# A change to a kernel

A Trainium2 kernel in raw Bass. Each change is traced through the code before it is run; then its result is given, and at the end why.

## The inputs

From the reference program:

~~~python
kernel_name = 'mk_gnn_preln_d1_gnn_r32_c66ab1'
~~~

The reference program's inputs, by name, type and shape:

~~~text
x: float32 [3125, 128]
src: int32 [53125]
dst: int32 [53125]
edge_attr_10: float32 [53125, 10]
edge_attr_4: float32 [53125, 4]
node_vec1: float32 [3125, 1]
L0_gnn_W_sc0: float32 [32, 32]
L0_gnn_W_sc1: float32 [32, 32]
L0_gnn_W_l10: float32 [32, 32]
L0_gnn_W_l11: float32 [32, 32]
L0_gnn_W_l20: float32 [64, 32]
L0_gnn_W_l21: float32 [64, 32]
L0_gnn_W_fc1: float32 [10, 100]
L0_gnn_W_fc2: float32 [100, 128]
~~~

## The kernel

This version passes the check below.

~~~python
import math
from contextlib import ExitStack
import concourse.bass as bass
from concourse import mybir
P = 128
NODES, FEAT, MUL = 3125, 128, 32
EDGES, BASIS, HID = 53125, 10, 100
CHUNKS = -(-NODES // P)
NP = CHUNKS * P
TQ = 4
QE = TQ * P
QUADS = -(-EDGES // QE)
BODY = 8
SLOTS = 8
EARLY = 4
TURNS = QUADS // BODY
TILES = QUADS * TQ
LEAD = 3
SLOTS_C = CHUNKS + LEAD
FLUSH_AT = (1, 4)
PAIRS = SLOTS_C // 2
FIRST_PAIR = LEAD // 2
WIN = 42
NK = 4
DIR = NK - 1
SUMS = slice((DIR - 1) * WIN, 2 * DIR * WIN)
AHEAD = 7
AGG_CUTS = (0, 24, 50, 76, 94)
LN_EPS = 1e-5
LEN_CUTS = (0, 2, 6, 10)
STD_AT = 3
WARM = 12
WARM_END = 1
ROUND_UP = 0.51
assert QUADS % BODY == 0 and SLOTS == BODY and EARLY < AHEAD < SLOTS
assert SLOTS_C == 2 * PAIRS and PAIRS > TURNS
C_SELF = math.sin(math.pi / 8) / math.sqrt(MUL)
C_AGG = (math.cos(math.pi / 8) / math.sqrt(2 * MUL) / math.sqrt(16.0)
         / math.sqrt(HID) / math.sqrt(MUL))
C_DOT = C_AGG / math.sqrt(3.0)
C_FC1 = 1.0 / math.sqrt(BASIS)
BATCHES = [(0, 4), (4, 8), (12, 13)]
GROUPS = [(c, min(4, CHUNKS - c)) for c in range(0, CHUNKS, 4)]
COLS = CHUNKS + EARLY * TQ
COL_BATCHES = BATCHES + [(CHUNKS + q * TQ, TQ) for q in range(EARLY)]
COL_GROUPS = GROUPS + [(CHUNKS + q * TQ, TQ) for q in range(EARLY)]
assert (len(GROUPS) - 2) % 3 == 2
BATCH_OF = [next(i for i, (b, m) in enumerate(COL_BATCHES) if b <= c < b + m) for c, _ in COL_GROUPS]
W_IN, W_SELF, W_AGG, W_DOT = 0, 128, 256, 384
W_COLS = W_DOT + 3 * 64
C_IDENT, C_NODE_W = 0, 128
C_FIRST = C_NODE_W + W_SELF
C_IOTA = C_NODE_W + W_COLS
C_DUE = C_IOTA + WIN
C_ATTR = C_DUE + QUADS
C_FC2 = C_ATTR + SLOTS_C
C_COLS = C_FC2 + P
def edge_conv_program(nc, x, consts, fc1_w, src_idx, dst_tiles, dst_quads,
                      edge_at, lengths, y_table, out):
    f32, i32 = mybir.dt.float32, mybir.dt.int32
    ALU = mybir.AluOpType
    ACT = mybir.ActivationFunctionType
    AX = mybir.AxisListType
    ctx = ExitStack()
    with ctx:
        def sb(name, shape, dt=f32):
            return ctx.enter_context(nc.sbuf_tensor(name, shape, dt))
        def pb(name):
            return ctx.enter_context(nc.psum_tensor(name, [P, 512], f32))
        def sem(name):
            return ctx.enter_context(nc.semaphore(name))
        out_sb = sb("out_sb", [P, SLOTS_C, FEAT])
        x_sb = out_sb[:, LEAD:, :]
        c_sb = sb("c_sb", [P, C_COLS])
        w_sb = c_sb[:, C_NODE_W:C_NODE_W + W_COLS]
        attr_all = c_sb[:, C_ATTR:C_ATTR + SLOTS_C]
        attr_sb = attr_all[:, LEAD:]
        fc2_sb = c_sb[0:HID, C_FC2:C_FC2 + P]
        stats = sb("stats", [P, COLS, 6])
        m_neg = sb("m_neg", [P, COLS])
        m_diff = sb("m_diff", [P, COLS])
        v_sum = sb("v_sum", [P, COLS])
        m_sq = sb("m_sq", [P, COLS])
        var = sb("var", [P, COLS])
        std = sb("std", [P, COLS])
        rstd = sb("rstd", [P, COLS])
        y_scale = sb("y_scale", [P, COLS])
        xn = sb("xn", [P, CHUNKS, FEAT])
        h_t = sb("h_t", [P, CHUNKS, P])
        y_sb = xn
        ones = sb("ones", [P, P])
        fc1_sb = sb("fc1_sb", [BODY * BASIS, BODY, HID])
        len_sb = sb("len_sb", [BODY * BASIS, (TURNS + 1) * QE])
        idx_sb = sb("idx_sb", [P, TILES + AHEAD * TQ], i32)
        idx_now = sb("idx_now", [P, SLOTS, TQ], i32)
        dst_sb = sb("dst_sb", [P, TILES + TQ], i32)
        dst_rel = sb("dst_rel", [P, TILES + TQ])
        ea_sb = sb("ea_sb", [P, TILES + TQ, NK])
        dq_sb = sb("dq_sb", [QUADS, QE], i32)
        q_min = sb("q_min", [QUADS, 1])
        q_max = sb("q_max", [QUADS, 1])
        q_span = sb("q_span", [QUADS, 1])
        diag = sb("diag", [QUADS, 2, QUADS])
        base_row = sb("base_row", [1, 1 + QUADS], i32)
        span_top = sb("span_top", [P, 1])
        rounds_sb = sb("rounds_sb", [P, 1], i32)
        slack = sb("slack", [P, QUADS])
        slack_min = sb("slack_min", [P, 1])
        one_round = sb("one_round", [P, 1])
        complete = sb("complete", [P, 1])
        again = sb("again", [P, 1], i32)
        h_sb = sb("h_sb", [HID, 2, QE])
        y_src = sb("y_src", [P, SLOTS, TQ, FEAT + 1])
        prod = sb("prod", [P, 2, TQ, 2, FEAT])
        sel = sb("sel", [P, 2, TQ, NK, WIN])
        agg = sb("agg", [P, NK, SLOTS_C * P])
        blank = sb("blank", [P, 1, 1])
        stage_sb = sb("stage_sb", [P, NK, 2, P])
        fc1_ps = [pb(f"fc1_ps{i}") for i in range(2)]
        w_ps = [pb(f"w_ps{i}") for i in range(2)]
        agg_ps = [pb(f"agg_ps{i}") for i in range(2)]
        win_ps = pb("win_ps")
        flush_ps = [pb("flush_ps"), win_ps]
        y_ps = w_ps + agg_ps
        self_ps = [flush_ps[0], win_ps, agg_ps[1]]
        s_x = [sem(f"s_x{i}") for i in range(len(BATCHES))]
        s_first = sem("s_first")
        s_const = sem("s_const")
        s_fc = sem("s_fc")
        s_idx = sem("s_idx")
        s_dst = sem("s_dst")
        s_dq = sem("s_dq")
        s_ea = sem("s_ea")
        s_len_first = sem("s_len_first")
        s_len = sem("s_len")
        s_ones = sem("s_ones")
        s_zero = sem("s_zero")
        s_chain = sem("s_chain")
        s_diag = sem("s_diag")
        s_win = sem("s_win")
        s_rounds = sem("s_rounds")
        s_mean = sem("s_mean")
        s_var = sem("s_var")
        s_std = sem("s_std")
        s_warm = sem("s_warm")
        s_xn = sem("s_xn")
        s_xt = sem("s_xt")
        s_ht = sem("s_ht")
        s_y = sem("s_y")
        s_ysb = sem("s_ysb")
        s_scaled = sem("s_scaled")
        s_early = sem("s_early")
        s_table = sem("s_table")
        s_self = sem("s_self")
        s_skip = sem("s_skip")
        s_wscaled = sem("s_wscaled")
        idx_staged = sem("idx_staged")
        y_free = sem("y_free")
        quads_begun = sem("quads_begun")
        gathered = [sem(f"gathered{j}") for j in range(SLOTS)]
        fc1_done = sem("fc1_done")
        silu_done = sem("silu_done")
        fc2_done = sem("fc2_done")
        sel_done = sem("sel_done")
        prod_a_done = sem("prod_a_done")
        prod_b_done = sem("prod_b_done")
        agg_done = sem("agg_done")
        summed = sem("summed")
        moved = sem("moved")
        s_blank = sem("s_blank")
        s_again = sem("s_again")
        staged = sem("staged")
        waits_met = sem("waits_met")
        cleared = sem("cleared")
        mapped = sem("mapped")
        flushed = sem("flushed")
        s_out = sem("s_out")
        landed = sem("landed")
        ident = c_sb[:, C_IDENT:C_IDENT + P]
        iota = c_sb[:, C_IOTA:C_IOTA + WIN]
        x_rows = x[:, 0:FEAT].rearrange("(c p) f -> p c f", p=P)
        y_early = y_src[:, 0:EARLY, :, :].rearrange("p q t f -> p (q t) f")
        def columns(chunks, c, n):
            if c < CHUNKS:
                return chunks[:, c:c + n, :]
            return y_early[:, c - CHUNKS:c - CHUNKS + n, 0:FEAT]
        y_rows = y_table.rearrange("(c p) f -> p c f", p=P)
        out_rows = out.rearrange("(c p) f -> p c f", p=P)
        def last_pairs(pair):
            return nc.s_assert_within(
                pair, FIRST_PAIR, PAIRS - 1,
                skip_runtime_bounds_check_because="the loop over them ends at PAIRS")
        def clear_agg(engine, part):
            cuts = [c * P // 4 for c in AGG_CUTS] + [SLOTS_C * P]
            where = agg[:, :, cuts[part]:cuts[part + 1]]
            if engine is not nc.scalar:
                engine.memset(where, 0.0).then_inc(s_zero, 1)
            else:
                engine.memzero(where).then_inc(s_zero, 1)
        block = ctx.enter_context(nc.Block())
        @block.sync
        def _(sp):
            def load_x(i):
                c, n = BATCHES[i]
                sp.dma_start(x_sb[:, c:c + n, :], x_rows[:, c:c + n, :]).then_inc(s_x[i], 16)
            def load_lengths(i):
                cols = slice(LEN_CUTS[i] * QE, (LEN_CUTS + (TURNS + 1,))[i + 1] * QE)
                sp.dma_start(len_sb[:, cols], lengths[:, cols]).then_inc(s_len if i else s_len_first, 16)
            sp.sem_inc(s_out, 16)
            sp.dma_start(idx_sb[:, :], src_idx).then_inc(s_idx, 16)
            load_x(0)
            sp.dma_start(c_sb[:, 0:C_FIRST], consts[:, 0:C_FIRST]).then_inc(s_first, 16)
            load_x(1)
            load_x(2)
            sp.dma_start(c_sb[:, C_FIRST:], consts[:, C_FIRST:]).then_inc(s_const, 16)
            sp.dma_start(dq_sb[:, :], dst_quads).then_inc(s_dq, 16)
            sp.dma_start(dst_sb[:, :], dst_tiles).then_inc(s_dst, 16)
            sp.dma_start(fc1_sb[:, :, :], fc1_w).then_inc(s_fc, 16)
            load_lengths(0)
            for g, (c, n) in enumerate(GROUPS):
                sp.wait_ge(s_ysb, g + 1)
                sp.dma_start(y_rows[:, c:c + n, :], y_sb[:, c:c + n, :]).then_inc(s_table, 16)
            sp.dma_start(ea_sb[:, :, :], edge_at).then_inc(s_ea, 16)
            for i in range(1, len(LEN_CUTS)):
                load_lengths(i)
            sp.wait_ge(s_again, 1)
            rounds = nc.sync.value_load(rounds_sb[0:1, 0:1], min_val=1, max_val=NP)
            first = nc.sync.value_load(again[0:1, 0:1], min_val=FIRST_PAIR, max_val=TURNS)
            with nc.sync.Fori(0, rounds) as r:
                with nc.sync.Fori(0, TURNS) as b:
                    turn = r * TURNS + b
                    sp.wait_ge(flushed, turn * 2 + 4)
                    sp.wait_ge(s_out, turn * 16 + 16)
                    sp.dma_start(out_rows[:, bass.ds(b * 2, 2), :],
                                 out_sb[:, bass.ds(b * 2, 2), :]).then_inc(s_out, 16)
            stores = rounds * TURNS + 1
            sp.wait_ge(s_out, stores * 16)
            sp.sem_inc(landed, 1)
            with nc.sync.Fori(0, PAIRS - first) as k:
                sp.wait_ge(flushed, (rounds * TURNS + k) * 2 + 4)
                c = last_pairs(first + k) * 2
                sp.dma_start(out_rows[:, bass.ds(c, 2), :],
                             out_sb[:, bass.ds(c, 2), :]).then_inc(s_out, 16)
                sp.wait_ge(s_out, stores * 16 + k * 16 + 16)
                sp.sem_inc(landed, 1)
        @block.gpsimd
        def _(pool):
            nc.gpsimd.memset(blank[:, :, :], 0.0).then_inc(s_blank, 1)
            clear_agg(nc.gpsimd, 0)
            pool.wait_ge(s_idx, 16)
            for q in range(EARLY):
                for t in range(TQ):
                    pool.indirect_dma_start(
                        y_src[:, q, t, :], None, x[:, :],
                        bass.IndirectOffsetOnAxis(idx_sb[:, q * TQ + t:q * TQ + t + 1], 0),
                    ).then_inc(gathered[q], 16)
            nc.gpsimd.memset(out_sb[:, 0:LEAD, :], 0.0).then_inc(s_blank, 1)
            clear_agg(nc.gpsimd, 3)
            def gather(j, step):
                pool.wait_ge(idx_staged, step + 1)
                pool.wait_ge(y_free, step + 1)
                pool.sem_inc(quads_begun, 1)
                slot = (j + EARLY) % SLOTS
                for t in range(TQ):
                    pool.indirect_dma_start(
                        y_src[:, slot, t, 0:FEAT], None, y_table[:, :],
                        bass.IndirectOffsetOnAxis(idx_now[:, slot, t:t + 1], 0),
                    ).then_inc(gathered[slot], 16)
            pool.wait_ge(s_rounds, 1)
            rounds = nc.gpsimd.value_load(rounds_sb[0:1, 0:1], min_val=1, max_val=NP)
            pool.wait_ge(s_table, 16 * len(GROUPS))
            with nc.gpsimd.Fori(1, rounds * TURNS) as b:
                for j in range(BODY):
                    gather(j, b * BODY + j)
            for j in range(BODY - EARLY):
                gather(j, rounds * QUADS + j)
        @block.scalar
        def _(act):
            nc.scalar.preload_act_table(ACT.Sqrt)
            clear_agg(nc.scalar, 2)
            def stage(q_col, slot):
                nc.scalar.copy(idx_now[:, slot, :], idx_sb[:, q_col]).then_inc(idx_staged, 1)
            act.wait_ge(s_idx, 16)
            act.sem_inc(idx_staged, BODY)
            for q in range(EARLY, AHEAD):
                stage(slice(q * TQ, (q + 1) * TQ), q)
            def centre(g):
                c, n = COL_GROUPS[g]
                act.wait_ge(s_mean, BATCH_OF[g] + 1)
                for k in range(c, c + n):
                    nc.scalar.activation(columns(xn, k, 1), columns(x_sb, k, 1), ACT.Identity,
                                         bias=m_neg[:, k:k + 1], scale=2.0).then_inc(s_xn, 1)
            def relu(g):
                c, n = COL_GROUPS[g]
                act.wait_ge(s_xt, g + 1)
                nc.scalar.activation(columns(h_t, c, n),
                                     fc1_ps[g % 2][:, 0:n * P].rearrange("p (n f) -> p n f", f=P),
                                     ACT.Relu).then_inc(s_ht, 1)
            def deviations(c, n, count):
                act.wait_ge(s_var, count)
                nc.scalar.activation(std[:, c:c + n], var[:, c:c + n], ACT.Sqrt).then_inc(s_std, 1)
            for g in range(len(GROUPS)):
                centre(g)
                if g == STD_AT:
                    deviations(0, CHUNKS, 1)
                if g >= 1:
                    relu(g - 1)
            relu(len(GROUPS) - 1)
            for g in range(len(GROUPS), len(COL_GROUPS)):
                centre(g)
                if g == len(COL_GROUPS) - 1:
                    deviations(CHUNKS, EARLY * TQ, 2)
                relu(g)
            def early_rows(q):
                c, n = COL_GROUPS[len(GROUPS) + q]
                act.wait_ge(s_y, len(GROUPS) + q + 1)
                for k in range(n):
                    last = nc.scalar.activation(y_early[:, c + k - CHUNKS, 0:FEAT],
                                                y_ps[(len(GROUPS) + q) % 4][:, k * P:(k + 1) * P],
                                                ACT.Copy, scale=y_scale[:, c + k:c + k + 1])
                last.then_inc(s_early, 1)
            def silu(i):
                nc.scalar.activation(h_sb[:, i, :], fc1_ps[i][0:HID, :], ACT.Silu,
                                     scale=C_FC1).then_inc(silu_done, 1)
            act.wait_ge(s_scaled, 1)
            for q in range(EARLY):
                early_rows(q)
                if q == 1:
                    nc.scalar.preload_act_table(ACT.Silu)
                    act.wait_ge(fc1_done, 1)
                    silu(0)
            clear_agg(nc.scalar, 4)
            act.wait_ge(s_rounds, 1)
            rounds = nc.scalar.value_load(rounds_sb[0:1, 0:1], min_val=1, max_val=NP)
            with nc.scalar.Fori(0, rounds) as r:
                with nc.scalar.Fori(0, TURNS) as b:
                    for j in range(BODY):
                        step = r * QUADS + b * BODY + j
                        act.wait_ge(fc1_done, step + 2)
                        silu((j + 1) % 2)
                        act.wait_ge(y_free, step + BODY + AHEAD + 1 - EARLY)
                        stage(bass.ds((b * BODY + j + AHEAD) * TQ, TQ), (j + AHEAD) % SLOTS)
        @block.vector
        def _(dve):
            links = [0]
            def link(ins):
                links[0] += 1
                ins.then_inc(s_chain, 1)
                dve.wait_ge(s_chain, links[0])
            def statistics(i):
                c, n = COL_BATCHES[i]
                if c < CHUNKS:
                    dve.wait_ge(s_x[i], 16)
                else:
                    dve.wait_ge(gathered[(c - CHUNKS) // TQ], 16 * TQ)
                for k in range(c, c + n):
                    last = nc.vector.bn_stats(stats[:, k, :], columns(x_sb, k, 1).rearrange("p o f -> p (o f)"))
                link(last)
                nc.vector.scalar_tensor_tensor(m_neg[:, c:c + n], stats[:, c:c + n, 1], -1.0,
                                               stats[:, c:c + n, 4], ALU.mult,
                                               ALU.subtract).then_inc(s_mean, 1)
            def variances(c, n):
                cs = slice(c, c + n)
                m0, v0, m1, v1 = (stats[:, cs, k] for k in (1, 2, 4, 5))
                nc.vector.tensor_tensor(v_sum[:, cs], v0, v1, ALU.add)
                link(nc.vector.tensor_tensor(m_diff[:, cs], m0, m1, ALU.subtract))
                nc.vector.tensor_scalar(v_sum[:, cs], v_sum[:, cs], 1.0 / FEAT, LN_EPS, ALU.mult, ALU.add)
                link(nc.vector.scalar_tensor_tensor(m_sq[:, cs], m_diff[:, cs], 0.25, m_diff[:, cs],
                                                    ALU.mult, ALU.mult))
                nc.vector.tensor_tensor(var[:, cs], m_sq[:, cs], v_sum[:, cs], ALU.add).then_inc(s_var, 1)
            def scales(c, n, attr_of, count):
                cs = slice(c, c + n)
                dve.wait_ge(s_std, count)
                link(nc.vector.reciprocal(rstd[:, cs], std[:, cs]))
                link(nc.vector.scalar_tensor_tensor(y_scale[:, cs], rstd[:, cs], 0.5, attr_of,
                                                    ALU.mult, ALU.mult))
            def table(g):
                c, n = COL_GROUPS[g]
                dve.wait_ge(s_y, g + 1)
                nc.vector.tensor_tensor(
                    columns(y_sb, c, n), y_ps[g % 4][:, 0:n * P].rearrange("p (c f) -> p c f", f=FEAT),
                    y_scale[:, c:c + n].unsqueeze(2).to_broadcast([P, n, FEAT]), ALU.mult).then_inc(s_ysb, 1)
            nc.vector.memset(ones[:, :], 1.0).then_inc(s_ones, 1)
            clear_agg(nc.vector, 1)
            dve.sem_inc(y_free, BODY + SLOTS - EARLY)
            dve.sem_inc(summed, 1)
            nb, ng = len(BATCHES), len(GROUPS)
            for i in range(nb):
                statistics(i)
            variances(0, CHUNKS)
            dve.wait_ge(s_const, 16)
            nc.vector.tensor_scalar(w_sb[:, W_SELF:W_AGG], w_sb[:, W_SELF:W_AGG], C_SELF, None,
                                    ALU.mult).then_inc(s_wscaled, 1)
            dve.wait_ge(s_dq, 16)
            nc.vector.tensor_reduce(q_min[:, :], dq_sb[:, :], AX.X, ALU.min)
            link(nc.vector.tensor_reduce(q_max[:, :], dq_sb[:, :], AX.X, ALU.max))
            link(nc.vector.tensor_tensor(q_span[:, :], q_max[:, :], q_min[:, :], ALU.subtract))
            for a, ends in enumerate((q_min, q_span)):
                last = nc.vector.tensor_scalar(diag[:, a, :], ident[0:QUADS, 0:QUADS], ends[:, 0:1], None,
                                               ALU.mult)
            last.then_inc(s_diag, 1)
            scales(0, CHUNKS, attr_sb, 1)
            for g in range(3):
                table(g)
            statistics(nb)
            for g in range(3, ng):
                table(g)
            statistics(nb + 1)
            dve.wait_ge(s_win, 1)
            nc.vector.tensor_scalar(base_row[:, 1:], win_ps[0:1, 0:QUADS], float(LEAD * P - WIN), None,
                                    ALU.add)
            nc.vector.tensor_tensor(slack[:, :], win_ps[:, 0:QUADS], c_sb[:, C_DUE:C_DUE + QUADS],
                                    ALU.subtract)
            link(nc.vector.tensor_reduce(span_top[:, :], win_ps[:, QUADS:2 * QUADS], AX.X, ALU.max))
            nc.vector.tensor_scalar(rounds_sb[:, :], span_top[:, :], 1.0 / WIN, ROUND_UP,
                                    ALU.mult, ALU.add).then_inc(s_rounds, 1)
            nc.vector.tensor_scalar(one_round[:, :], span_top[:, :], float(WIN), float(TURNS - FIRST_PAIR),
                                    ALU.is_lt, ALU.mult)
            link(nc.vector.tensor_reduce(slack_min[:, :], slack[:, :], AX.X, ALU.min))
            link(nc.vector.scalar_tensor_tensor(complete[:, :], slack_min[:, :], 0.0, one_round[:, :],
                                                ALU.is_ge, ALU.mult))
            nc.vector.tensor_scalar(again[:, :], complete[:, :], float(FIRST_PAIR), None,
                                    ALU.add).then_inc(s_again, 1)
            for q in range(2, EARLY):
                statistics(nb + q)
            variances(CHUNKS, EARLY * TQ)
            dve.wait_ge(s_dst, 16)
            nc.vector.tensor_tensor(
                dst_rel[:, 0:TILES].rearrange("p (q t) -> p q t", t=TQ),
                dst_sb[:, 0:TILES].rearrange("p (q t) -> p q t", t=TQ),
                win_ps[:, 0:QUADS].unsqueeze(2).to_broadcast([P, QUADS, TQ]), ALU.subtract)
            link(nc.vector.tensor_tensor(dst_rel[:, TILES:], dst_sb[:, TILES:],
                                         win_ps[:, 0:1].to_broadcast([P, TQ]), ALU.subtract))
            link(nc.vector.tensor_scalar(dst_rel[:, 0:TILES], dst_rel[:, 0:TILES], float(WIN), None,
                                         ALU.add))
            nc.vector.tensor_scalar(w_sb[:, W_AGG:W_DOT], w_sb[:, W_AGG:W_DOT], C_AGG, None, ALU.mult)
            for lo, hi, scale in ((0, 32, C_AGG), (32, 64, C_DOT), (64, 128, C_DOT)):
                last = nc.vector.tensor_scalar(w_sb[lo:hi, W_DOT:], w_sb[lo:hi, W_DOT:], scale, None,
                                               ALU.mult)
            last.then_inc(s_wscaled, 1)
            def build_sel(col, i):
                for t in range(TQ):
                    last = nc.vector.scalar_tensor_tensor(
                        sel[:, i, t, :, :],
                        iota.unsqueeze(1).to_broadcast([P, NK, WIN]),
                        dst_rel[:, bass.ds(col + t, 1)],
                        ea_sb[:, bass.ds(col + t, 1), :].rearrange("p o k -> p (o k)").unsqueeze(2)
                        .to_broadcast([P, NK, WIN]),
                        ALU.is_equal, ALU.mult)
                last.then_inc(sel_done, 1)
            scales(CHUNKS, EARLY * TQ, y_early[:, :, FEAT], 2)
            dve.sem_inc(s_scaled, 1)
            dve.wait_ge(s_ea, 16)
            build_sel(TILES, 0)
            dve.wait_ge(s_rounds, 1)
            dve.wait_ge(s_again, 1)
            rounds = nc.vector.value_load(rounds_sb[0:1, 0:1], min_val=1, max_val=NP)
            for g, (c, n) in enumerate(GROUPS):
                dve.wait_ge(s_self, g + 1)
                ps = self_ps[g % 3]
                for k in range(n):
                    last = nc.vector.scalar_tensor_tensor(
                        x_sb[:, c + k, :], ps[:, k * P:(k + 1) * P], y_scale[:, c + k:c + k + 1],
                        x_sb[:, c + k, :], ALU.mult, ALU.add)
                last.then_inc(s_skip, 1)
                if g == len(GROUPS) - 2:
                    dve.wait_ge(s_skip, g + 1)
                    nc.vector.memset(agg_ps[1][:, SUMS], 0.0).then_inc(agg_done, 1)
            dve.wait_ge(s_zero, 5)
            dve.wait_ge(s_early, EARLY)
            def add_sums(base, i, step):
                dve.wait_ge(agg_done, step + 1)
                dve.wait_ge(summed, step + 1)
                here = agg[:, :, bass.ds(base, WIN)]
                nc.vector.tensor_tensor(
                    here, here, agg_ps[i][:, SUMS].rearrange("p (k n) -> p k n", k=NK),
                    ALU.add).then_inc(summed, 1)
            def stage(c, half, n, adds):
                dve.wait_ge(mapped, n)
                dve.wait_ge(summed, adds)
                dve.sem_inc(waits_met, 1)
                nc.vector.tensor_copy(stage_sb[:, :, half, :],
                                      agg[:, :, bass.ds(c * P, P)]).then_inc(staged, 1)
            def clear(c, n):
                dve.wait_ge(staged, n)
                dve.sem_inc(waits_met, 1)
                nc.vector.tensor_copy(agg[:, :, bass.ds(c * P, P)],
                                      blank[:, :, :].to_broadcast([P, NK, P])).then_inc(cleared, 1)
                dve.wait_ge(cleared, n)
            def to_output(c, half, n, turn):
                dve.wait_ge(mapped, n + 2)
                dve.wait_ge(flushed, n + 1)
                dve.wait_ge(s_out, turn * 16 + 16)
                rows = out_sb[:, bass.ds(c, 1), :].rearrange("p o f -> p (o f)")
                nc.vector.scalar_tensor_tensor(
                    rows, flush_ps[half][:, 0:P], attr_all[:, bass.ds(c, 1)], rows,
                    ALU.mult, ALU.add).then_inc(flushed, 1)
            dve.sem_inc(mapped, 2)
            dve.sem_inc(flushed, 2)
            dve.wait_ge(s_blank, 2)
            with nc.vector.Fori(0, rounds) as r:
                dve.wait_ge(sel_done, r * QUADS + 1)
                nc.vector.tensor_scalar(dst_rel[:, :], dst_rel[:, :], float(WIN), None,
                                        ALU.subtract).then_inc(moved, 1)
                nc.vector.tensor_copy(base_row[:, 0:1], base_row[:, QUADS:]).then_inc(moved, 1)
                dve.wait_ge(moved, r * 3 + 2)
                nc.vector.tensor_scalar(base_row[:, 1:], base_row[:, 1:], float(WIN), float(SLOTS_C * P - WIN),
                                        ALU.add, ALU.min).then_inc(moved, 1)
                dve.wait_ge(moved, r * 3 + 3)
                dve.sem_inc(waits_met, 1)
                with nc.vector.Fori(0, TURNS) as b:
                    turn = r * TURNS + b
                    for j in range(BODY):
                        i = j % 2
                        quad = b * BODY + j
                        step = r * QUADS + quad
                        base = nc.vector.value_load(base_row[0:1, bass.ds(quad, 1)],
                                                    min_val=0, max_val=SLOTS_C * P - WIN)
                        if j == BODY - 1:
                            last_base = nc.vector.value_load(base_row[0:1, QUADS:QUADS + 1],
                                                             min_val=0, max_val=SLOTS_C * P - WIN)
                            first = nc.vector.value_load(again[0:1, 0:1], min_val=FIRST_PAIR, max_val=TURNS)
                        dve.wait_ge(fc2_done, step + 1)
                        dve.wait_ge(gathered[j], turn * (16 * TQ) + 16 * TQ)
                        w = w_ps[i][:, :].rearrange("p (t k u) -> p t k u", t=TQ, k=4)
                        y = y_src[:, j, :, 0:FEAT].rearrange("p t (k u) -> p t k u", k=4)
                        pr = prod[:, i, :, :, :].rearrange("p t a (k u) -> p t a k u", k=4)
                        nc.vector.tensor_tensor(
                            pr[:, :, :, 0, :], w[:, :, 0:2, :],
                            y[:, :, 0:1, :].to_broadcast([P, TQ, 2, MUL]), ALU.mult)
                        nc.vector.tensor_tensor(
                            pr[:, :, 0, 1:4, :], w[:, :, 2:3, :].to_broadcast([P, TQ, 3, MUL]),
                            y[:, :, 1:4, :], ALU.mult).then_inc(prod_a_done, 1)
                        nc.vector.tensor_tensor(
                            pr[:, :, 1, 1:4, :], w[:, :, 3:4, :].to_broadcast([P, TQ, 3, MUL]),
                            y[:, :, 1:4, :], ALU.mult).then_inc(prod_b_done, 1)
                        add_sums(base, 1 - i, step)
                        dve.wait_ge(prod_b_done, step + 1)
                        dve.sem_inc(y_free, 1)
                        build_sel((quad + 1) * TQ, (j + 1) % 2)
                        for k, at in enumerate(FLUSH_AT):
                            n = turn * 2 + k + 1
                            if j == at:
                                stage(b * 2 + k, k, n, step + 2)
                                clear(b * 2 + k, n)
                            if j == at + 2:
                                to_output(b * 2 + k, k, n, turn)
            add_sums(last_base, (QUADS - 1) % 2, rounds * QUADS)
            with nc.vector.Fori(0, PAIRS - first) as k:
                n = (rounds * TURNS + k) * 2 + 1
                c = last_pairs(first + k) * 2
                for half in range(2):
                    stage(c + half, half, n + half, rounds * QUADS + 2)
                for half in range(2):
                    to_output(c + half, half, n + half, rounds * TURNS)
        @block.tensor
        def _(pe):
            pe.wait_ge(s_ones, 1)
            for _ in range(WARM):
                last = nc.tensor.matmul(win_ps[:, 0:P], ones[:, :], ones[:, :], start=True, stop=True)
            last.then_inc(s_warm, 1)
            pe.wait_ge(s_first, 16)
            ng = len(COL_GROUPS)
            def transposes(g):
                c, n = COL_GROUPS[g]
                if g >= 2:
                    pe.wait_ge(s_ht, g - 1)
                for k in range(n):
                    pe.wait_ge(s_xn, c + k + 1)
                    last = nc.tensor.transpose(fc1_ps[g % 2][:, k * P:(k + 1) * P],
                                               columns(xn, c + k, 1).rearrange("p o f -> p (o f)"), ident)
                last.then_inc(s_xt, 1)
            def maps(g):
                c, n = COL_GROUPS[g]
                pe.wait_ge(s_ht, g + 1)
                if g >= 4:
                    pe.wait_ge(s_ysb, g - 3)
                for k in range(n):
                    last = nc.tensor.matmul(y_ps[g % 4][:, k * P:(k + 1) * P],
                                            columns(h_t, c + k, 1).rearrange("p o f -> p (o f)"),
                                            w_sb[:, W_IN:W_IN + P], start=True, stop=True)
                last.then_inc(s_y, 1)
            for g in range(len(GROUPS)):
                transposes(g)
                if g:
                    maps(g - 1)
            maps(len(GROUPS) - 1)
            pe.wait_ge(s_diag, 1)
            pe.wait_ge(s_warm, 1)
            nc.tensor.matmul(win_ps[:, 0:2 * QUADS], ones[0:QUADS, :],
                             diag[:, :, :].rearrange("q a n -> q (a n)"),
                             start=True, stop=True).then_inc(s_win, 1)
            def self_maps(g):
                c, n = GROUPS[g]
                if g == 1:
                    pe.wait_ge(s_wscaled, 2)
                if g == 2:
                    pe.wait_ge(s_early, 1)
                if g >= 3:
                    pe.wait_ge(s_skip, g - 2)
                for k in range(n):
                    last = nc.tensor.matmul(self_ps[g % 3][:, k * P:(k + 1) * P], h_t[:, c + k, :],
                                            w_sb[:, W_SELF:W_SELF + P], start=True, stop=True)
                last.then_inc(s_self, 1)
            pe.wait_ge(s_wscaled, 1)
            for g in range(len(GROUPS), ng):
                transposes(g)
                if g >= ng - 2:
                    self_maps(g - (ng - 2))
                maps(g)
            def fc1(col, group, i):
                nc.tensor.matmul(fc1_ps[i][0:HID, :], fc1_sb[:, group, :], len_sb[:, col],
                                 start=True, stop=True).then_inc(fc1_done, 1)
            def fc2(i):
                for t in range(TQ):
                    last = nc.tensor.matmul(w_ps[i][:, t * P:(t + 1) * P], h_sb[:, i, t * P:(t + 1) * P],
                                            fc2_sb[:, :], start=True, stop=True)
                last.then_inc(fc2_done, 1)
            pe.wait_ge(s_rounds, 1)
            pe.wait_ge(s_again, 1)
            rounds = nc.tensor.value_load(rounds_sb[0:1, 0:1], min_val=1, max_val=NP)
            first = nc.tensor.value_load(again[0:1, 0:1], min_val=FIRST_PAIR, max_val=TURNS)
            pe.wait_ge(s_fc, 16)
            pe.wait_ge(s_len_first, 16)
            pe.wait_ge(s_ht, ng)
            fc1(slice(0, QE), 0, 0)
            for g in range(2, 5):
                self_maps(g)
            fc1(slice(0, QE), 1, 1)
            pe.wait_ge(s_early, 2)
            pe.wait_ge(silu_done, 1)
            fc2(0)
            for g in range(5, len(GROUPS)):
                self_maps(g)
            pe.wait_ge(s_skip, len(GROUPS))
            pe.wait_ge(s_early, EARLY)
            def linear(half, n):
                pe.wait_ge(staged, n)
                pe.wait_ge(flushed, n)
                o = flush_ps[half][:, 0:P]
                nc.tensor.matmul(o, stage_sb[:, 0, half, :], w_sb[:, W_AGG:W_AGG + P], start=True, stop=False)
                for d in range(3):
                    cols = o.rearrange("p (k u) -> p k u", k=4)[:, 0:d + 2:d + 1, :]
                    wd = w_sb[:, W_DOT + 64 * d:W_DOT + 64 * (d + 1)].rearrange("p (k u) -> p k u", k=2)
                    last = nc.tensor.matmul(cols, stage_sb[:, 1 + d, half, :], wd, start=False, stop=(d == 2))
                last.then_inc(mapped, 1)
            pe.wait_ge(s_len, 16 * (len(LEN_CUTS) - 1))
            with nc.tensor.Fori(0, rounds) as r:
                with nc.tensor.Fori(0, TURNS) as b:
                    for j in range(BODY):
                        i = j % 2
                        step = r * QUADS + b * BODY + j
                        pe.wait_ge(silu_done, step + 2)
                        fc2((j + 1) % 2)
                        fc1(bass.ds((b + (j + 2) // BODY) * QE, QE), (j + 2) % BODY, i)
                        pe.wait_ge(sel_done, step + 1)
                        pe.wait_ge(prod_a_done, step + 1)
                        for t in range(TQ):
                            nc.tensor.matmul(agg_ps[i][:, 0:DIR * WIN], prod[:, i, t, 0, :],
                                             sel[:, i, t, 1:NK, :].rearrange("p k n -> p (k n)"),
                                             start=(t == 0), stop=(t == TQ - 1))
                        pe.wait_ge(prod_b_done, step + 1)
                        for t in range(TQ):
                            last = nc.tensor.matmul(agg_ps[i][:, DIR * WIN:2 * DIR * WIN], prod[:, i, t, 1, :],
                                                    sel[:, i, t, 0:DIR, :].rearrange("p k n -> p (k n)"),
                                                    start=(t == 0), stop=(t == TQ - 1))
                        last.then_inc(agg_done, 1)
                        for k, at in enumerate(FLUSH_AT):
                            if j == at + 1:
                                linear(k, (r * TURNS + b) * 2 + k + 1)
            for _ in range(WARM_END):
                last = nc.tensor.matmul(w_ps[1][:, :], ones[:, :], h_t[:, 0:4, :].rearrange("p c f -> p (c f)"),
                                        start=True, stop=True)
            last.then_inc(s_warm, 1)
            with nc.tensor.Fori(0, PAIRS - first) as k:
                for half in range(2):
                    linear(half, (rounds * TURNS + k) * 2 + half + 1)
def kernel(x, src, dst, edge_attr_10, edge_attr_4, node_vec1, L0_gnn_W_sc0, L0_gnn_W_sc1,
           L0_gnn_W_l10, L0_gnn_W_l11, L0_gnn_W_l20, L0_gnn_W_l21, L0_gnn_W_fc1, L0_gnn_W_fc2):
    import numpy as np
    import concourse.bacc as bacc
    from concourse.bass_utils import run_bass_kernel_spmd
    f = np.float32
    def by_direction(a):
        v = a[:, MUL:].reshape(-1, MUL, 3).transpose(0, 2, 1).reshape(-1, 3 * MUL)
        return np.concatenate([a[:, :MUL], v], axis=1)
    def padded(a, rows):
        o = np.zeros((rows,) + a.shape[1:], a.dtype)
        o[:a.shape[0]] = a
        return o
    def blocks(w0, w1):
        o = np.zeros((FEAT, FEAT), f)
        for k, w in enumerate((w0, w1, w1, w1)):
            o[k * MUL:(k + 1) * MUL, k * MUL:(k + 1) * MUL] = w
        return o
    x, src, dst = np.asarray(x), np.asarray(src), np.asarray(dst)
    ea, lens = np.asarray(edge_attr_4), np.asarray(edge_attr_10)
    w20, w21 = np.asarray(L0_gnn_W_l20), np.asarray(L0_gnn_W_l21)
    E = QUADS * QE
    consts = np.zeros((P, C_COLS), f)
    node_w = consts[:, C_NODE_W:C_NODE_W + W_COLS]
    node_w[:, W_IN:W_IN + P] = blocks(L0_gnn_W_l10, L0_gnn_W_l11)
    node_w[:, W_SELF:W_SELF + P] = blocks(L0_gnn_W_sc0, L0_gnn_W_sc1)
    node_w[:, W_AGG:W_AGG + P] = blocks(w20[:MUL], w21[MUL:])
    for d in range(3):
        c = W_DOT + 64 * d
        node_w[MUL * (d + 1):MUL * (d + 2), c:c + MUL] = w20[MUL:]
        node_w[:MUL, c + MUL:c + 2 * MUL] = w21[:MUL]
    consts[:, C_ATTR + LEAD:C_ATTR + SLOTS_C] = padded(np.asarray(node_vec1), NP).reshape(CHUNKS, P).T
    consts[:HID, C_FC2:C_FC2 + P] = L0_gnn_W_fc2
    consts[:, C_IDENT:C_IDENT + P] = np.eye(P, dtype=f)
    consts[:, C_IOTA:C_IOTA + WIN] = np.arange(WIN, dtype=f)
    for turn in range(TURNS):
        for k, at in enumerate(FLUSH_AT):
            consts[:, C_DUE + turn * BODY + at:C_DUE + QUADS] = max(0, (turn * 2 + k + 1 - LEAD) * P)
    fc1_w = np.zeros((BODY, BASIS, BODY, HID), f)
    for j in range(BODY):
        fc1_w[j, :, j] = L0_gnn_W_fc1
    def tiles(a, extra):
        t = a.reshape((TILES, P) + a.shape[1:])
        t = t.transpose((1, 0) + tuple(range(2, t.ndim)))
        return np.concatenate([t, t[:, :extra]], axis=1)
    src_p = padded(src, E)
    dst_p = np.concatenate([dst, np.repeat(dst[-1:], E - EDGES)])
    len_p = padded(lens, E).reshape(TURNS, BODY, QE, BASIS).transpose(1, 3, 0, 2).reshape(
        BODY * BASIS, TURNS * QE)
    arrays = {
        "x": np.concatenate([by_direction(padded(x, NP)), padded(np.asarray(node_vec1), NP)], axis=1),
        "consts": consts,
        "fc1_w": fc1_w.reshape(BODY * BASIS, BODY, HID),
        "src_idx": tiles(src_p, AHEAD * TQ),
        "dst_tiles": tiles(dst_p, TQ),
        "dst_quads": dst_p.reshape(QUADS, QE),
        "edge_at": tiles(padded(np.roll(ea, -1, axis=1), E), TQ),
        "lengths": np.concatenate([len_p, len_p[:, :QE]], axis=1),
    }
    arrays = {f"{k}_dram": np.ascontiguousarray(a) for k, a in arrays.items()}
    nc = bacc.Bacc("TRN2", target_bir_lowering=False, num_devices=1)
    args = [nc.dram_tensor(k, a.shape, mybir.dt.from_np(a.dtype), kind="ExternalInput").ap()
            for k, a in arrays.items()]
    y_table = nc.dram_tensor("y_table", (NP, FEAT), mybir.dt.float32, kind="Internal").ap()
    out = nc.dram_tensor("out_dram", (SLOTS_C * P, FEAT), mybir.dt.float32, kind="ExternalOutput").ap()
    edge_conv_program(nc, *args, y_table, out)
    o = run_bass_kernel_spmd(nc, [arrays], core_ids=[0]).results[0]["out_dram"][LEAD * P:LEAD * P + NODES]
    v = o[:, MUL:].reshape(NODES, 3, MUL).transpose(0, 2, 1).reshape(NODES, 3 * MUL)
    return np.concatenate([o[:, :MUL], v], axis=1)
~~~

## The check

Each version is built for the chip and then run in the instruction-level simulator with its race detector on. The run must end, and the outputs must be finite and agree with the reference within bounds. A version can fail by a data race, a semaphore race, a deadlock, NaN or inf, wrong values, a read of memory that it has not written, or a refusal by the build. The simulator fills memory that was never written with NaN and refuses most reads of bytes that still belong to an earlier tile. The race detector takes semaphore waits and drains, with what follows from them, as order. Queue order serves between TensorE's matmuls and transposes, except in the row-tile case below; on another engine it does not order a compute instruction's write after an earlier compute instruction's read, whatever the distance. It also counts as data races, when nothing orders them, two engines on one PSUM bank and 32-partition quadrant, reads included; two matmuls from different row tiles of one tiling mode into one bank and quadrant; and two Pool instructions in which different Q7 cores both read or both write the same 16 partitions, the cores being counted from each operand's start partition. A wait on an engine's compute instruction covers its earlier compute instructions. Most reads of SBUF or PSUM bytes last written under another tensor's name are refused, padding included.

## Change 1, to the kernel above

~~~diff
--- before.py
+++ after.py
@@ -120,9 +120,11 @@
         w_ps = [pb(f"w_ps{i}") for i in range(2)]
         agg_ps = [pb(f"agg_ps{i}") for i in range(2)]
         win_ps = pb("win_ps")
-        flush_ps = [pb("flush_ps"), win_ps]
+        flush_ps = pb("flush_ps")
+        last_ps = [flush_ps, w_ps[0]]
+        iota_ps = win_ps[:, 0:WIN]
         y_ps = w_ps + agg_ps
-        self_ps = [flush_ps[0], win_ps, agg_ps[1]]
+        self_ps = [flush_ps, win_ps, agg_ps[1]]
         s_x = [sem(f"s_x{i}") for i in range(len(BATCHES))]
         s_first = sem("s_first")
         s_const = sem("s_const")
@@ -154,6 +156,7 @@
         s_self = sem("s_self")
         s_skip = sem("s_skip")
         s_wscaled = sem("s_wscaled")
+        s_iota = sem("s_iota")
         idx_staged = sem("idx_staged")
         y_free = sem("y_free")
         quads_begun = sem("quads_begun")
@@ -438,11 +441,11 @@
                 last = nc.vector.tensor_scalar(w_sb[lo:hi, W_DOT:], w_sb[lo:hi, W_DOT:], scale, None,
                                                ALU.mult)
             last.then_inc(s_wscaled, 1)
-            def build_sel(col, i):
+            def build_sel(col, i, places):
                 for t in range(TQ):
                     last = nc.vector.scalar_tensor_tensor(
                         sel[:, i, t, :, :],
-                        iota.unsqueeze(1).to_broadcast([P, NK, WIN]),
+                        places.unsqueeze(1).to_broadcast([P, NK, WIN]),
                         dst_rel[:, bass.ds(col + t, 1)],
                         ea_sb[:, bass.ds(col + t, 1), :].rearrange("p o k -> p (o k)").unsqueeze(2)
                         .to_broadcast([P, NK, WIN]),
@@ -451,7 +454,7 @@
             scales(CHUNKS, EARLY * TQ, y_early[:, :, FEAT], 2)
             dve.sem_inc(s_scaled, 1)
             dve.wait_ge(s_ea, 16)
-            build_sel(TILES, 0)
+            build_sel(TILES, 0, iota)
             dve.wait_ge(s_rounds, 1)
             dve.wait_ge(s_again, 1)
             rounds = nc.vector.value_load(rounds_sb[0:1, 0:1], min_val=1, max_val=NP)
@@ -466,6 +469,8 @@
                 if g == len(GROUPS) - 2:
                     dve.wait_ge(s_skip, g + 1)
                     nc.vector.memset(agg_ps[1][:, SUMS], 0.0).then_inc(agg_done, 1)
+            nc.vector.tensor_copy(iota_ps, iota).then_inc(s_iota, 1)
+            dve.wait_ge(s_iota, 1)
             dve.wait_ge(s_zero, 5)
             dve.wait_ge(s_early, EARLY)
             def add_sums(base, i, step):
@@ -487,13 +492,13 @@
                 nc.vector.tensor_copy(agg[:, :, bass.ds(c * P, P)],
                                       blank[:, :, :].to_broadcast([P, NK, P])).then_inc(cleared, 1)
                 dve.wait_ge(cleared, n)
-            def to_output(c, half, n, turn):
+            def to_output(c, ps, n, turn):
                 dve.wait_ge(mapped, n + 2)
                 dve.wait_ge(flushed, n + 1)
                 dve.wait_ge(s_out, turn * 16 + 16)
                 rows = out_sb[:, bass.ds(c, 1), :].rearrange("p o f -> p (o f)")
                 nc.vector.scalar_tensor_tensor(
-                    rows, flush_ps[half][:, 0:P], attr_all[:, bass.ds(c, 1)], rows,
+                    rows, ps[:, 0:P], attr_all[:, bass.ds(c, 1)], rows,
                     ALU.mult, ALU.add).then_inc(flushed, 1)
             dve.sem_inc(mapped, 2)
             dve.sem_inc(flushed, 2)
@@ -537,14 +542,14 @@
                         add_sums(base, 1 - i, step)
                         dve.wait_ge(prod_b_done, step + 1)
                         dve.sem_inc(y_free, 1)
-                        build_sel((quad + 1) * TQ, (j + 1) % 2)
+                        build_sel((quad + 1) * TQ, (j + 1) % 2, iota_ps)
                         for k, at in enumerate(FLUSH_AT):
                             n = turn * 2 + k + 1
                             if j == at:
                                 stage(b * 2 + k, k, n, step + 2)
                                 clear(b * 2 + k, n)
                             if j == at + 2:
-                                to_output(b * 2 + k, k, n, turn)
+                                to_output(b * 2 + k, flush_ps, n, turn)
             add_sums(last_base, (QUADS - 1) % 2, rounds * QUADS)
             with nc.vector.Fori(0, PAIRS - first) as k:
                 n = (rounds * TURNS + k) * 2 + 1
@@ -552,7 +557,7 @@
                 for half in range(2):
                     stage(c + half, half, n + half, rounds * QUADS + 2)
                 for half in range(2):
-                    to_output(c + half, half, n + half, rounds * TURNS)
+                    to_output(c + half, last_ps[half], n + half, rounds * TURNS)
         @block.tensor
         def _(pe):
             pe.wait_ge(s_ones, 1)
@@ -634,10 +639,10 @@
                 self_maps(g)
             pe.wait_ge(s_skip, len(GROUPS))
             pe.wait_ge(s_early, EARLY)
-            def linear(half, n):
+            def linear(half, n, ps, read):
                 pe.wait_ge(staged, n)
-                pe.wait_ge(flushed, n)
-                o = flush_ps[half][:, 0:P]
+                pe.wait_ge(flushed, read)
+                o = ps[:, 0:P]
                 nc.tensor.matmul(o, stage_sb[:, 0, half, :], w_sb[:, W_AGG:W_AGG + P], start=True, stop=False)
                 for d in range(3):
                     cols = o.rearrange("p (k u) -> p k u", k=4)[:, 0:d + 2:d + 1, :]
@@ -667,14 +672,16 @@
                         last.then_inc(agg_done, 1)
                         for k, at in enumerate(FLUSH_AT):
                             if j == at + 1:
-                                linear(k, (r * TURNS + b) * 2 + k + 1)
+                                n = (r * TURNS + b) * 2 + k + 1
+                                linear(k, n, flush_ps, n + 1)
             for _ in range(WARM_END):
                 last = nc.tensor.matmul(w_ps[1][:, :], ones[:, :], h_t[:, 0:4, :].rearrange("p c f -> p (c f)"),
                                         start=True, stop=True)
             last.then_inc(s_warm, 1)
             with nc.tensor.Fori(0, PAIRS - first) as k:
                 for half in range(2):
-                    linear(half, (rounds * TURNS + k) * 2 + half + 1)
+                    n = (rounds * TURNS + k) * 2 + half + 1
+                    linear(half, n, last_ps[half], n + 1 - half)
 def kernel(x, src, dst, edge_attr_10, edge_attr_4, node_vec1, L0_gnn_W_sc0, L0_gnn_W_sc1,
            L0_gnn_W_l10, L0_gnn_W_l11, L0_gnn_W_l20, L0_gnn_W_l21, L0_gnn_W_fc1, L0_gnn_W_fc2):
     import numpy as np
~~~

### Trace

1. The hunks in order.
- Banks: `flush_ps` becomes one tensor, `last_ps = [flush_ps, w_ps[0]]`, `iota_ps = win_ps[:, 0:WIN]`, and `self_ps` keeps its three banks.
- Semaphore `s_iota` is added.
- `build_sel` takes `places`. The first call passes `iota`, and the call in the loop passes `iota_ps`.
- A DVE `tensor_copy(iota_ps, iota)` is added, followed by a wait on `s_iota`.
- `to_output` takes a bank: `flush_ps` in the loop, `last_ps[half]` in the tail.
- `linear` takes `ps` and `read`. The wait is `flushed >= n + 1` in the loop and `n + 1 - half` in the tail.

2. Numbers: CHUNKS 25, QUADS 104, TURNS 13, SLOTS_C 28, PAIRS 14, seven GROUPS. The PSUM tensors are fc1 ×2, w ×2, agg ×2, win and flush. That is eight banks, as before, since `last_ps` and `iota_ps` only alias existing tensors. Every former `flush_ps[...]` subscript by half is replaced: `self_ps`, `to_output` and `linear` now use the tensor itself or `ps`.

3. Is the iota copy ordered after the earlier uses of `win_ps`? DVE queue order does not order a write after an earlier read here. The earlier uses are the warm-up matmuls, the window matmul, the DVE reads for `base_row`, `slack`, `span_top` and `dst_rel`, and self maps with g%3==1 (g = 1 and 4). The last DVE read is the skip instruction at g=4, with `ps = self_ps[1]`. At g=5 (`len(GROUPS) - 2`) stands `dve.wait_ge(s_skip, g + 1)`, so s_skip >= 6. That covers the skips of g=0..5 and everything before them. The copy comes after g=6, hence after that wait. The write-after-read is closed.

4. Is the copy ordered after TensorE's writes to that bank? `self_maps(4)` is TensorE's last write to `win_ps`. DVE passed `dve.wait_ge(s_self, 5)` and later 7 before the copy. After that TensorE writes fc1, w, agg and flush banks only: `linear` uses `flush_ps` or `last_ps`, and the closing warm-up uses `w_ps[1]`. ScalarE reads fc1 banks and `y_ps`, which is w and agg. So no other engine enters the win bank during the loop, and the collision rule for one bank and quadrant, which the Trainium skill's PSUM page applies to reads too, has no second party.

5. Is the copy legal, and are its bytes valid when read? The source is `c_sb[:, C_IOTA:C_IOTA+42]`, fp32, loaded under `s_const`, which DVE waited for before its first weight scaling. The destination is fp32 PSUM, 128 by 42, which VectorE may write. The PSUM page says VectorE writes do not touch the written bits, but no matmul follows in that bank. `dve.wait_ge(s_iota, 1)` sits between the copy and the first in-loop `build_sel`, so the read-after-write is ordered, and both accesses go through the name `win_ps`. The values 0..41 are exact.

6. Is the new `build_sel` operand legal? In `scalar_tensor_tensor`, in0 is PSUM, in1 is `ea_sb` in SBUF, and the scalar is `dst_rel` in SBUF. The same PSUM page allows one tensor input from PSUM, and there is exactly one. The broadcast of [P, 42] to [P, 4, 42] is the same form as with `iota`. The first call, `build_sel(TILES, 0, iota)`, stands before the copy and correctly still reads SBUF.

7. One flush bank in the loop. `flushed` starts at 2 and each `to_output` adds 1, so after items 1..n-1 it stands at n+1. `linear` for n waits for n+1, that is, until the previous read of `flush_ps` has completed.
- First trip: n=1 waits for 2, met by the `sem_inc`. Earlier skip reads of flush_ps (g=0, 3, 6) are closed by `pe.wait_ge(s_skip, 7)`.
- n=2 at PE j=5 waits for 3, from the DVE output at j=3.
- Turn 6, k=0: n=13 waits for 14, reached by item 12, output at j=6 of turn 5.
- On the read side, DVE waits `mapped >= n + 2`, and `mapped` starts at 2, so linear n is finished. Linear n+1 cannot start until `flushed` is n+2. Writes and reads of the bank alternate strictly.

8. Can the tighter wait make a cycle? PE at j=5 needs the DVE output at j=3. That needs `mapped` from PE j=2, `agg_done >= 4` (the memset plus PE steps 0..2), and `fc2_done >= 4` (the initial one plus those at j=0..2), all issued before PE j=5. For k=0 at PE j=2, the previous output was at DVE j=6 of the former turn. It needs linear from PE j=5 and `s_out >= turn*16+16`, whose last store waits `flushed` = 2·turn+2, already reached. No cycle arises.

9. Tail, k=0, one round: half 0 has n=27 and read 28; half 1 has n=28 and read 28+1-1 = 28. After 26 loop items `flushed` is 28, so both start once the loop's outputs are read. If half 1 had needed 29, it would have waited only on half 0's output, which does not depend on it. DVE stages both halves, with mapped >= 27 and 28; the count is 28 after the loop. It then outputs half 0 from `flush_ps` while PE may write `w_ps[0]`, a different bank. Half 1 is read after mapped >= 30. The next k has n=29, 30, both waiting for 30, which is both outputs of k=0. The last pair follows the same arithmetic.

10. Is `w_ps[0]` free at the tail? The last real DVE reader is quad 102 (j=6), and PE waited `prod_b_done >= step+1` at j=6 before j=7. The surplus `fc2(0)` at j=7 writes that bank from TensorE and has no reader. The half-1 matmul follows it on TensorE, where queue order serves, both starting at row 0. Its `start=True` clears the bank's bits and overwrites 0:128. The three accumulations then add inside those columns, and nothing else accumulates in that bank. ScalarE's early rows from `w_ps` were covered by `s_early >= EARLY`.

11. `stage_sb` reuse is still held by `dve.wait_ge(mapped, n)`, which is linear n-2 done. The stores keep their `flushed` thresholds, since increments per item are unchanged. `flushed` increments remain a single chain, because each `to_output` waits n+1 before adding, so the new PE thresholds cannot be met by a different increment. `s_iota` has one increment and one wait.

12. Weighing: no fault was found. The riskiest new access is the write of `iota_ps` over the bank read at g=4, closed by `dve.wait_ge(s_skip, g + 1)` at g=5. Next is the reuse of `w_ps[0]` in the tail, closed by `pe.wait_ge(prod_b_done, step + 1)` and the `flushed` wait. The version is expected to pass.

Verdict before the run: it passes the check (chance of passing: 92 in 100).

### Result

The version passed the check. It also gave the right result on a Trainium2 chip.

## Why change 1 passed

A near version failed with a data race:

~~~text
PsumBankConflict: PSUM bank conflict (core 0): DVE READ(win_ps) and the earlier PE WRITE(win_ps) both use PSUM bank 6, partitions 0-31, and nothing orders them: the earlier instruction is PE instruction #209 and engine DVE is only synchronized with PE instructions through #195.
Prior Instruction I-2157 :  PE Matmult wait:S[flushed]>=R[PE_tmp_2153] out=[dt.float32@win_ps_set:[[512, 128], [1, 128]]] in=[dt.float32@c_sb_set+384:[[1006, 128], [1, 128]], dt.float32@stage_sb_set+128:[[1024, 128], [1, 128]]] start_tensor_calc=True stop_tensor_calc=False tile_size=(128, 128) tile_position=(0, 0) 
[cut]
~~~

From that version to this one (the hunks that bear on the fault; one other is left out):

~~~diff
--- before.py
+++ after.py
@@ -121,8 +121,9 @@
         agg_ps = [pb(f"agg_ps{i}") for i in range(2)]
         win_ps = pb("win_ps")
-        iota_ps = win_ps[:, P:P + WIN]
-        flush_ps = [pb("flush_ps"), win_ps]
+        flush_ps = pb("flush_ps")
+        last_ps = [flush_ps, w_ps[0]]
+        iota_ps = win_ps[:, 0:WIN]
         y_ps = w_ps + agg_ps
-        self_ps = [flush_ps[0], win_ps, agg_ps[1]]
+        self_ps = [flush_ps, win_ps, agg_ps[1]]
         s_x = [sem(f"s_x{i}") for i in range(len(BATCHES))]
         s_first = sem("s_first")
@@ -492,5 +493,5 @@
                                       blank[:, :, :].to_broadcast([P, NK, P])).then_inc(cleared, 1)
                 dve.wait_ge(cleared, n)
-            def to_output(c, half, n, turn):
+            def to_output(c, ps, n, turn):
                 dve.wait_ge(mapped, n + 2)
                 dve.wait_ge(flushed, n + 1)
@@ -498,5 +499,5 @@
                 rows = out_sb[:, bass.ds(c, 1), :].rearrange("p o f -> p (o f)")
                 nc.vector.scalar_tensor_tensor(
-                    rows, flush_ps[half][:, 0:P], attr_all[:, bass.ds(c, 1)], rows,
+                    rows, ps[:, 0:P], attr_all[:, bass.ds(c, 1)], rows,
                     ALU.mult, ALU.add).then_inc(flushed, 1)
             dve.sem_inc(mapped, 2)
@@ -549,5 +550,5 @@
                                 clear(b * 2 + k, n)
                             if j == at + 2:
-                                to_output(b * 2 + k, k, n, turn)
+                                to_output(b * 2 + k, flush_ps, n, turn)
             add_sums(last_base, (QUADS - 1) % 2, rounds * QUADS)
             with nc.vector.Fori(0, PAIRS - first) as k:
@@ -557,5 +558,5 @@
                     stage(c + half, half, n + half, rounds * QUADS + 2)
                 for half in range(2):
-                    to_output(c + half, half, n + half, rounds * TURNS)
+                    to_output(c + half, last_ps[half], n + half, rounds * TURNS)
         @block.tensor
         def _(pe):
@@ -639,8 +640,8 @@
             pe.wait_ge(s_skip, len(GROUPS))
             pe.wait_ge(s_early, EARLY)
-            def linear(half, n):
+            def linear(half, n, ps, read):
                 pe.wait_ge(staged, n)
-                pe.wait_ge(flushed, n)
-                o = flush_ps[half][:, 0:P]
+                pe.wait_ge(flushed, read)
+                o = ps[:, 0:P]
                 nc.tensor.matmul(o, stage_sb[:, 0, half, :], w_sb[:, W_AGG:W_AGG + P], start=True, stop=False)
                 for d in range(3):
@@ -672,5 +673,6 @@
                         for k, at in enumerate(FLUSH_AT):
                             if j == at + 1:
-                                linear(k, (r * TURNS + b) * 2 + k + 1)
+                                n = (r * TURNS + b) * 2 + k + 1
+                                linear(k, n, flush_ps, n + 1)
             for _ in range(WARM_END):
                 last = nc.tensor.matmul(w_ps[1][:, :], ones[:, :], h_t[:, 0:4, :].rearrange("p c f -> p (c f)"),
@@ -679,5 +681,6 @@
             with nc.tensor.Fori(0, PAIRS - first) as k:
                 for half in range(2):
-                    linear(half, (rounds * TURNS + k) * 2 + half + 1)
+                    n = (rounds * TURNS + k) * 2 + half + 1
+                    linear(half, n, last_ps[half], n + 1 - half)
 def kernel(x, src, dst, edge_attr_10, edge_attr_4, node_vec1, L0_gnn_W_sc0, L0_gnn_W_sc1,
            L0_gnn_W_l10, L0_gnn_W_l11, L0_gnn_W_l20, L0_gnn_W_l21, L0_gnn_W_fc1, L0_gnn_W_fc2):
~~~

The easiest break was the window bank. `build_sel` now reads `iota_ps`, which lies in `win_ps`, on every quad of the loop. The rule, from the check and the Trainium skill's PSUM page, is that two engines on one bank and quadrant must be ordered, reads included, even at disjoint columns.

The near version broke it. Its `flush_ps = [pb("flush_ps"), win_ps]` made `linear` write columns 0 to 127 of `win_ps` for half 1, while `iota_ps` sat at columns 128 to 169. The message shows that matmul: output `win_ps`, input `stage_sb` at +128, wait on `flushed`. The DVE read is likely a `build_sel`, since the message does not name it.

Here `flush_ps = pb("flush_ps")` and `last_ps = [flush_ps, w_ps[0]]` keep `linear` out of `win_ps`. TensorE's last write there is `self_maps(4)`, which DVE has awaited through `s_self` before the copy.

The price is one flush bank for both halves in the loop. `linear(k, n, flush_ps, n + 1)` pays it: with `flushed` starting at 2, n+1 is reached only after item n-1 has been read out. In the tail, half 1 uses `w_ps[0]`, whose last DVE reader, quad 102, is covered by `pe.wait_ge(prod_b_done, step + 1)`.

The trace in hindsight. The forecast was right. Step 4 decided it: after `self_maps(4)` no other engine enters the window bank, which is exactly what the near version's matmul violated. Steps 7, 9 and 10 close the cost of that move, the single flush bank and the tail's use of `w_ps[0]`. Recounted: item 13 waits for 14; with one round the tail waits for 28, 28, then 30, 30. The pass agrees with step 8's finding of no cycle and step 6's legal PSUM operand. Tails after more than one round are not shown by the printed result.

To carry over. When a constant that VectorE reads throughout a loop is moved into PSUM, list every instruction of another engine that still touches that bank and quadrant, at any columns. If another buffer moves out to make room, recount the waits of the bank it now shares.
